# A change to a kernel

A Trainium2 kernel in Tile for eight cores. Each change is traced through the code before it is run; then its result is given, and at the end why.

## The inputs

From the reference program:

~~~python
kernel_name = 'mk_decoder_preln_d1_seqx_r8_98e815'
~~~

The reference program's inputs, by name, type and shape, before any split over the cores:

~~~text
x: bfloat16 [32, 128, 128]
ctx_1024: bfloat16 [32, 128, 128]
L0_attn_W_query: bfloat16 [128, 128]
L0_attn_W_key: bfloat16 [128, 128]
L0_attn_W_value: bfloat16 [128, 128]
L0_xattn_w_q: bfloat16 [128, 128]
L0_xattn_b_q: bfloat16 [128]
L0_xattn_w_k: bfloat16 [128, 128]
L0_xattn_b_k: bfloat16 [128]
L0_xattn_w_v: bfloat16 [128, 128]
L0_xattn_b_v: bfloat16 [128]
L0_xattn_w_o: bfloat16 [128, 128]
L0_xattn_b_o: bfloat16 [128]
L0_ffn_gate_w: bfloat16 [8, 128]
L0_ffn_w1: bfloat16 [8, 128, 512]
L0_ffn_b1: bfloat16 [8, 512]
L0_ffn_w2: bfloat16 [8, 512, 128]
L0_ffn_b2: bfloat16 [8, 128]
~~~

## The kernel

This version passes the check below. Parts that the changes do not touch are left out, as marked.

~~~python
import ml_dtypes
import numpy as np
from concourse import bass, mybir
from concourse.libnrt import PhysicalAddress, get_dma_mask_from_physical
from concourse.libnrt import logical_to_physical_core_id
BF = mybir.dt.bfloat16
F32 = mybir.dt.float32
I32 = mybir.dt.int32
ALU = mybir.AluOpType
ACT = mybir.ActivationFunctionType
AX = mybir.AxisListType
ENG = mybir.EngineType
P = 128
NB = 4
NE = 8
NF = 4
# ... lines 17 to 23 left out
def _consts():
    tok = np.arange(P)
    mask_kq = (tok[:, None] <= tok[None, :]).astype(np.float32)
    neg_qk = np.where(mask_kq.T > 0, 0.0, -1e9)
    hm = np.stack([((tok // 8) % 4 == r) for r in range(4)], axis=1).astype(np.float32)
    return np.concatenate([mask_kq, neg_qk, hm], axis=1).astype(ml_dtypes.bfloat16)
class Obj:
    pass
class Buf:
# ... lines 33 to 39 stand in the diff
        self.busy = busy or {}
        self.t0 = t0
    def op(self, eng, dur, fn, r=(), w=(), ready=0, mode="n", bias=0):
        i = len(self.ops)
        o = Obj()
        o.eng = eng if isinstance(eng, dict) else {eng: dur}
        o.fn, o.ready, o.mode, o.i, o.bias = fn, ready, mode, i, bias
        o.deps = set()
        o.bufs = {k for k in (*r, *w) if isinstance(k, Buf)}
        for k in o.bufs:
            k.left += 1
        for k in r:
            if k in self.last_w:
                o.deps.add(self.last_w[k])
        for k in w:
            if k in self.last_w:
                o.deps.add(self.last_w[k])
            o.deps |= self.readers.get(k, set())
        for k in w:
            self.last_w[k] = i
            self.readers[k] = set()
        for k in r:
            self.readers.setdefault(k, set()).add(i)
        o.deps.discard(i)
        self.ops.append(o)
        return i
# ... lines 66 to 72 left out
    def run(self, filler=None):
# ... lines 74 to 80 left out
        free = {e: self.t0 for e in "PADG"}
        slots = {k: [self.t0] * n for k, n in self.SLOTS.items()}
        mode = "n"
        left = {o.i for o in ops}
        waiting = {o.i: len(o.deps) for o in ops}
        ready = {o.i for o in ops if not o.deps}
        order = []
        while left:
            best = []
            for i in ready:
                o = ops[i]
                need = {}
                for bf in o.bufs:
                    if bf.slot is None:
                        need.setdefault(bf.kind, []).append(bf)
                tb = o.ready
                ok = True
                for k, v in need.items():
                    av = sorted(x for x in slots[k] if x is not None)
                    if len(av) < len(v):
                        ok = False
                        break
                    tb = max(tb, av[len(v) - 1])
                if not ok:
                    continue
                for e, dur in o.eng.items():
                    t = max(tb, free[e])
                    for d in o.deps:
                        t = max(t, ops[d].end + self.lat(ops[d].e, e))
                    dd = dur + (110 if e == "P" and o.mode != mode else 0)
                    best.append((t, t + dd, o.prio, i, e, dd))
            assert best, "no operation can run"
            mine = {}
            for c in best:
                if c[3] not in mine or c[1] < mine[c[3]][1]:
                    mine[c[3]] = c
            first = min(mine.values(), key=lambda c: (c[0], -c[2]))
            pick = first
            for c in mine.values():
                if c[4] == first[4] and c[2] > pick[2] and c[0] <= first[0] + 0.35 * first[5]:
                    pick = c
# ... lines 122 to 127 stand in the diff
            for bf in o.bufs:
                if bf.slot is None:
                    av = slots[bf.kind]
                    j = min((x, q) for q, x in enumerate(av) if x is not None)[1]
                    bf.slot, av[j] = j, None
                bf.left -= 1
                if bf.left == 0:
                    slots[bf.kind][bf.slot] = end + 150
            order.append(o)
            left.discard(i)
            ready.discard(i)
            for u in users[i]:
# ... lines 140 to 151 stand in the diff
    nc = tc.nc
    out = outs[0]
    bfc_d = nc.inline_tensor(_consts(), name="bfc")
    with (
        tc.sbuf_pool(name="const", bufs=1) as cp,
        tc.sbuf_pool(name="work", bufs=1) as wp,
        tc.psum_pool(name="psM", bufs=1) as pM,
    ):
        nc.scalar.preload_act_table_set("natural_log_exp_and_others")
        ident = cp.tile([P, P], BF, name="ident")
        nc.gpsimd.memset(ident[:], 0.0)
        nc.gpsimd.affine_select(
            out=ident[:], in_=ident[:], compare_op=ALU.not_equal, fill=1.0, base=0, pattern=[[-1, P]], channel_multiplier=1
        )
        ident = ident[:]
        x = cp.tile([P, NB, P], BF, name="x")
        ctx = cp.tile([P, NB, P], BF, name="ctx")
        xd = ins["x"].rearrange("b t d -> t b d")
        cd = ins["ctx_1024"].rearrange("b t d -> t b d")
        W = {}
        def ldw(eng, n):
            W[n] = cp.tile([P, P], BF, name=n)
            eng.dma_start(out=W[n][:], in_=ins[n][:, :])
        bfc = cp.tile([P, 2 * P + 4], BF, name="bfcs")
        cols = cp.tile([P, 2], BF, name="cols")
        gw = cp.tile([NE, P], BF, name="gw")
        b2 = cp.tile([NE, P], BF, name="b2")
        bo = cp.tile([1, P], BF, name="bo")
        nc.sync.dma_start(out=x[:, 0:1], in_=xd[:, 0:1])
        ldw(nc.scalar, "L0_attn_W_query")
# ... lines 182 to 195 left out
        mask = bfc[:, 0:P]
        neg = bfc[:, P : 2 * P]
        hm = bfc[:, 2 * P :]
# ... lines 199 to 201 left out
        w2 = cp.tile([P, NE, NF, P], BF, name="w2")
        w1d = ins["L0_ffn_w1"]
        def ldw1(e):
            nc.sync.dma_start(out=w1r[:, e : e + 2], in_=w1d[e : e + 2].rearrange("e d f -> d e f"))
            nc.sync.dma_start(out=w1l[:, e : e + 2], in_=w1d[e : e + 2, P - 1, :].unsqueeze(0).broadcast_to([P, 2, NF * P]))
        def ldw2(e):
            nc.sync.dma_start(out=w2[:, e : e + 4], in_=ins["L0_ffn_w2"][e : e + 4].rearrange("e (p a) h -> p e a h", a=NF))
# ... lines 209 to 215 left out
        dz = cp.tile([P, P], BF, name="dz")
        nc.vector.memset(dz[:], 0.0)
        ones = cp.tile([1, P], BF, name="ones")
        nc.vector.memset(ones[:], 1.0)
        onec = cp.tile([P, 1], BF, name="onec")
        nc.vector.memset(onec[:], 1.0)
        epst = cp.tile([P, 1], F32, name="epst")
        nc.vector.memset(epst[:], EPS)
        V1 = wp.tile([P, NB, P + 1], BF, name="V1")
        nc.vector.memset(V1[:, :, P:], 1.0)
        Vx = wp.tile([P, NB, 16, 9], BF, name="Vx")
        nc.vector.memset(Vx[:, :, :, 8:], 1.0)
        xn3 = wp.tile([P, NB, P], BF, name="xn3")
        nc.vector.memset(xn3[:, :, P - 1 :], 1.0)
        Rall = wp.tile([P, NB, 17], F32, name="Rall")
        xnT = wp.tile([P, NB, P], BF, name="xnT")
        G = wp.tile([P, NB, P], BF, name="G")
        x1 = wp.tile([P, NB, P], F32, name="x1")
        x2 = wp.tile([P, NB, P], F32, name="x2")
        QT = wp.tile([P, NB, P], BF, name="QT")
# ... lines 236 to 246 stand in the diff
        gwT = cp.tile([P, NE], BF, name="gwT")
        gwf = cp.tile([NE, 1], F32, name="gwf")
        gw2 = cp.tile([NE, P], BF, name="gw2")
        NR = NB * 17
        t1 = wp.tile([P, NR], F32, name="t1")
# ... lines 252 to 271 stand in the diff
            else:
                nc.vector.tensor_copy(o, i)
        CP128 = {"A": 158, "D": 131}
# ... lines 275 to 288 stand in the diff
        E_ = per("E", [16, P], BF)
        PT_ = per("PT", [16, P], BF)
        On_ = per("On", [16, 8], BF)
        OT_ = per("OT", [P], BF)
        t8_ = per("t8", [8], F32)
        nm_ = per("nm", [1], F32)
        ex_ = per("ex", [NE], F32)
        sm_ = per("sm", [1], F32)
        rr_ = per("rr", [1], F32)
        gg_ = per("gg", [NE], F32)
# ... lines 299 to 330 stand in the diff
                lambda e: nc.tensor.matmul(ap(m2)[:, :P], lhsT=xnT[:, b], rhs=W["L0_attn_W_value"][:], start=True, stop=True),
                r=[K("xnT")],
                w=[m2],
# ... lines 334 to 343 stand in the diff
            pl.op(
                "D",
                263,
                lambda e: nc.vector.scalar_tensor_tensor(out=x1[:, b], in0=ap(m4)[:, 0:P], scalar=r16, in1=xb, op0=ALU.mult, op1=ALU.add),
# ... lines 348 to 356 stand in the diff
                lambda e: nc.tensor.matmul(ap(m5)[:, :P], lhsT=W["L0_xattn_w_q"][:], rhs=xn2T_[b], start=True, stop=True),
                r=[K("xn2T")],
                w=[m5],
                ready=5400,
            )
            def qt(e):
                if e == "A":
                    nc.scalar.activation(QT[:, b], ap(m5)[:, :P], ACT.Identity, bias=bq8[:], scale=float(8**-0.5))
                else:
                    nc.vector.tensor_scalar(out=QT[:, b], in0=ap(m5)[:, :P], scalar1=float(8**-0.5), scalar2=bq8[:], op0=ALU.mult, op1=ALU.add)
# ... lines 367 to 376 stand in the diff
                        for r in range(4):
                            nc.tensor.matmul(
                                ap(sb[i])[:, r * P : (r + 1) * P],
                                lhsT=KTm[32 * j : 32 * j + 32, b, r],
                                rhs=QT[32 * j : 32 * j + 32, b],
# ... lines 382 to 388 stand in the diff
                    pl.op(
                        "A",
                        478,
                        lambda e, Ej=Ej, s=sb[i]: nc.scalar.activation(Ej.rearrange("p h q -> p (h q)"), ap(s), ACT.Exp),
# ... lines 393 to 434 stand in the diff
            pl.op("D", 69, lambda e: nc.vector.tensor_scalar(out=nm, in0=t8[:, 0:1], scalar1=-1.0, scalar2=None, op0=ALU.mult), r=[K("t8")], w=[K("nm")])
            pl.op(
                "A",
                244,
                lambda e: nc.scalar.activation(ex, ap(m)[:, :NE], ACT.Exp, bias=nm, scale=1.0, accum_out=sm),
                r=[m, K("nm")],
                w=[K("ex"), K("sm")],
            )
            pl.op("D", 75, lambda e: nc.vector.reciprocal(rr, sm), r=[K("sm")], w=[K("rr")])
            pl.op(
                "D",
                133,
                lambda e: nc.vector.scalar_tensor_tensor(out=gg, in0=ap(m)[:, :NE], scalar=t8[:, 1:2], in1=ex, op0=ALU.is_ge, op1=ALU.mult),
                r=[m, K("t8"), K("ex")],
# ... lines 449 to 458 stand in the diff
            K = lambda n: (n, b)
# ... lines 460 to 466 stand in the diff
                    for a in range(NF):
                        nc.tensor.matmul(ap(hp)[:, a * P : (a + 1) * P], lhsT=wv[:, a], rhs=xn3T[:, b], start=True, stop=True)
                pl.op("P", 4 * 68, f1, r=[K("xn3T"), ("w1", e_)], w=[hp])
                def relu(e, hp=hp, hT=hT):
                    hf = hT.rearrange("p a t -> p (a t)")
                    if e == "A":
                        nc.scalar.activation(hf, ap(hp), ACT.Relu)
                    else:
# ... lines 475 to 500 stand in the diff
                        lambda e, tk=tk: nc.gpsimd.tensor_tensor(out=tm[:, 0], in0=tm[:, 0], in1=tk, op=ALU.add),
# ... lines 502 to 529 stand in the diff
            pl.op("A", 158, lambda e: nc.scalar.activation(BT[:], ap(m)[:, :P], ACT.Copy, scale=float(P**-0.5)), r=[m], w=["BT"], bias=2000)
# ... lines 531 to 540 stand in the diff
                    lambda e, b=b, m=m: nc.tensor.matmul(ap(m)[:, :P], lhsT=W["L0_xattn_w_k"][:], rhs=ctxT[:, b], start=True, stop=True),
                    r=[K("ctxT")],
                    w=[m],
# ... lines 544 to 560 stand in the diff
                    lambda e, b=b, m2=m2: nc.tensor.matmul(ap(m2)[:, :P], lhsT=ctxT[:, b], rhs=W["L0_xattn_w_v"][:], start=True, stop=True),
                    r=[K("ctxT")],
                    w=[m2],
                )
# ... lines 565 to 573 stand in the diff
            pl.op("P", 2 * mm(P), bop, w=[m], ready=8000)
            pl.op("D", 198, lambda e: nc.vector.tensor_copy(bo2[:], ap(m)[0:1, :P]), r=[m], w=["bo2"])
            pl.op("D", 69, lambda e: nc.vector.tensor_copy(gwf[:], gw[:, P - 1 : P]), w=["gwf"], ready=8000)
# ... lines 577 to 585 stand in the diff
                    "G",
                    1105,
                    lambda e, e_=e_: nc.gpsimd.tensor_tensor(out=w1[: P - 1, e_], in0=w1r[: P - 1, e_], in1=w1l[: P - 1, e_], op=ALU.subtract),
                    w=[("w1", e_)],
                    ready=arr[e_ // 2],
                    bias=3000 - 300 * e_,
                )
        def plan_check(pl):
            Rf = Rall[:].rearrange("p b c -> p (b c)")
            rk = [("rx", b) for b in range(NB)] + [("R16", b) for b in range(NB)]
            pl.op("D", 110, lambda e: nc.vector.tensor_scalar(out=t1[:], in0=Rf, scalar1=LO, scalar2=None, op0=ALU.is_ge), r=rk, w=["t1"])
            pl.op(
                "D", 140, lambda e: nc.vector.scalar_tensor_tensor(out=t2[:], in0=Rf, scalar=HI, in1=t1[:], op0=ALU.is_le, op1=ALU.mult), r=rk + ["t1"], w=["t2"]
            )
            def red(e):
# ... lines 601 to 607 stand in the diff
        with tc.manual_schedule(engines=ALL):
            pl = Plan()
            plan_weights(pl)
            plan_ctx(pl)
            plan_small(pl)
            for b in range(NB):
                plan_attn(pl, b)
            for b in range(NB):
                plan_xattn(pl, b)
            for b in range(NB):
                plan_gates(pl, b)
            plan_check(pl)
            for b in PRE:
                plan_ffn(pl, b)
            pl.run(fill)
        okv = nc.values_load(oki[0:1, 0:1], min_val=0, max_val=P * NR)
        def exact(br):
            sb = {}
            for n, src in {"x": x, "xnT": xnT, "G": G, "V1": V1, "Vx": Vx, "KTm": KTm}.items():
                t = wp.tile([P] + list(src.shape[2:]), BF, name="s" + n)
                nc.vector.tensor_copy(t[:].unsqueeze(1), src[:, bass.ds(br, 1)])
                sb[n] = t
            def tile_(n, shape, dt):
                return wp.tile(shape, dt, name="z" + n)
            def ln(src, dst, n=P):
                st, mv, rs = tile_("st", [P, 6], F32), tile_("mv", [P, 2], F32), tile_("rs", [P, 1], F32)
                nc.vector.bn_stats(out=st[:], in_=src)
                nc.vector.bn_aggr(out=mv[:], in_=st[:])
                nc.scalar.activation(rs[:], mv[:, 1:2], ACT.Ln, bias=epst[:], scale=1.0)
# ... lines 637 to 645 stand in the diff
            nc.vector.tensor_reduce(out=m[:], in_=S0[:, :P], axis=AX.X, op=ALU.max, negate=True)
            nc.scalar.activation(Pt[:], S0[:, :P], ACT.Exp, bias=m[:], scale=1.0)
            tr(P1[:], Pt[:])
            nc.tensor.matmul(S0[:, : P + 1], lhsT=P1[:], rhs=sb["V1"][:], start=True, stop=True)
            r1 = tile_("r1", [P, 17], F32)
            x1s, x2s = tile_("x1", [P, P], F32), tile_("x2", [P, P], F32)
            nc.vector.reciprocal(r1[:, 16:17], S0[:, P : P + 1])
            nc.vector.scalar_tensor_tensor(out=x1s[:], in0=S0[:, 0:P], scalar=r1[:, 16:17], in1=sb["x"][:], op0=ALU.mult, op1=ALU.add)
            xns, xTs, QTs = tile_("xn", [P, P], BF), tile_("xT", [P, P], BF), tile_("QT", [P, P], BF)
            ln(x1s, xns)
# ... lines 656 to 664 stand in the diff
                        S0[:, r * P : (r + 1) * P], lhsT=QTs[32 * j : 32 * j + 32], rhs=sb["KTm"][32 * j : 32 * j + 32, r], start=True, stop=True
                    )
                nc.vector.tensor_tensor(out=Ss[:], in0=S0[:].rearrange("p (r k) -> p r k", r=4), in1=neg.unsqueeze(1).broadcast_to([P, 4, P]), op=ALU.add)
                nc.vector.tensor_reduce(out=mx[:], in_=Ss[:], axis=AX.X, op=ALU.max)
# ... lines 669 to 676 stand in the diff
            On, OT = tile_("On", [P, 16, 8], BF), tile_("OT", [P, P], BF)
            nc.vector.tensor_tensor(out=On[:], in0=O[:, :, 0:8], in1=r1[:, 0:16].unsqueeze(2).broadcast_to([P, 16, 8]), op=ALU.mult)
            tr(OT[:], On[:].rearrange("p h d -> p (h d)"))
            nc.tensor.matmul(S0[:, :P], lhsT=OT[:], rhs=W["L0_xattn_w_o"][:], start=True, stop=False)
            nc.tensor.matmul(S0[:, :P], lhsT=ones[:], rhs=bo2[:], start=False, stop=True)
            nc.vector.tensor_tensor(out=x2s[:], in0=S0[:, :P], in1=x1s[:], op=ALU.add)
            xn3s, xn3Ts = tile_("xn3", [P, P], BF), tile_("xn3T", [P, P], BF)
# ... lines 684 to 686 left out
            t8, ex, sm, gs = tile_("t8", [P, 8], F32), tile_("ex", [P, NE], F32), tile_("sm", [P, 1], F32), tile_("g", [P, NE], BF)
            nc.tensor.matmul(S0[:, :NE], lhsT=xn3Ts[:], rhs=gwT[:], start=True, stop=True)
            nc.vector.max(out=t8[:], in_=S0[:, :NE])
            nc.vector.tensor_scalar(out=m[:], in0=t8[:, 0:1], scalar1=-1.0, scalar2=None, op0=ALU.mult)
            nc.scalar.activation(ex[:], S0[:, :NE], ACT.Exp, bias=m[:], scale=1.0, accum_out=sm[:])
            nc.vector.reciprocal(sm[:], sm[:])
            nc.vector.scalar_tensor_tensor(out=ex[:], in0=S0[:, :NE], scalar=t8[:, 1:2], in1=ex[:], op0=ALU.is_ge, op1=ALU.mult)
            nc.vector.tensor_scalar(out=gs[:], in0=ex[:], scalar1=sm[:], scalar2=None, op0=ALU.mult)
            gTs = wp.tile([NE, P], BF, name="zgT")
            tr(gTs[:], gs[:])
            nc.tensor.matmul(S0[:, :P], lhsT=gTs[:], rhs=b2[:], start=True, stop=True)
# ... lines 698 to 703 stand in the diff
            w1e = wp.tile([P, NF * P], BF, name="w1e")
            w2e = wp.tile([P, NF, P], BF, name="w2e")
            ge = wp.tile([P, NPRE], F32, name="ge")
            nc.vector.tensor_copy(w1e[:].unsqueeze(1), w1[:, bass.ds(er, 1)])
            nc.vector.tensor_copy(w2e[:].unsqueeze(1), w2[:, bass.ds(er, 1)])
            nc.vector.tensor_copy(ge[:].unsqueeze(2), g[:, 0:NPRE, bass.ds(er, 1)])
# ... lines 710 to 719 stand in the diff
            tmp = wp.tile([P, NPRE, P], F32, name="tmpx")
            nc.vector.tensor_tensor(out=tmp[:], in0=yp, in1=ge[:].unsqueeze(2).broadcast_to([P, NPRE, P]), op=ALU.mult)
            nc.vector.tensor_tensor(out=acc, in0=acc, in1=tmp[:], op=ALU.add)
        with tc.If(okv != P * NR, preferred_fallthrough_block=False):
            with tc.For_i(0, NB) as br:
                exact(br)
            accx = wp.tile([P, NPRE, P], F32, name="accx")
            nc.vector.tensor_copy(accx[:], base[:, 0:NPRE])
            with tc.For_i(0, NE) as er:
                ffn_exact(er, accx[:])
            nc.vector.tensor_copy(ob[:, 0:NPRE], accx[:])
        recv = cp.tile([P, 8, NB, P], BF, name="recv")
        def send(cc, sem, b0, b1):
            nc.sync.dma_start(out=out[b0:b1].rearrange("b t d -> t b d"), in_=ob[:, b0:b1])
            for arm in tc.SwitchCoreId([ENG.Pool, ENG.SP]):
# ... lines 735 to 742 left out
                    for b in range(b0, b1):
                        nc.sync.dma_start(out=out[4:32].rearrange("(r b) t d -> t r b d", r=7)[:, :, b], in_=recv[:, 1:8, b])
                else:
                    pa_ = PhysicalAddress.from_phys(phys[0] % 128, node_id=arm.node_id_4)
                    cc.remote_dma(recv[:, rank, b0:b1], ob[:, b0:b1], remote_sem=sem, pid=pa_.pnc, routing_id=pa_.rid, dma_engine_mask=masks[rank])
        with tc.collective(replica_groups=[list(range(8))], shared_outs=[recv[:]], sems=1 + len(POST)) as cc:
            send(cc, cc.sems[0], 0, NPRE)
# ... lines 750 to 755 stand in the diff
~~~

## The check

Each version is built for the chip and then run in the instruction-level simulator with its race detector on. The run must end, and the outputs must be finite and agree with the reference within bounds. A version can fail by a data race, a semaphore race, a deadlock, NaN or inf, wrong values, a read of memory that it has not written, or a refusal by the build. The simulator fills memory that was never written with NaN and refuses most reads of bytes that still belong to an earlier tile. Tile gives a tile its slot at its first write; tiles of one tag take their slots in the order in which the code first writes them, while other ready work may be reordered; a deadlock over slots is found when the kernel is built. The race detector takes semaphore waits and drains, with what follows from them, as order. Queue order serves between TensorE's matmuls and transposes, except in the row-tile case below; on another engine it does not order a compute instruction's write after an earlier compute instruction's read, whatever the distance. It also counts as data races, when nothing orders them, two engines on one PSUM bank and 32-partition quadrant, reads included; two matmuls from different row tiles of one tiling mode into one bank and quadrant; and two Pool instructions in which different Q7 cores both read or both write the same 16 partitions, the cores being counted from each operand's start partition. A wait on an engine's compute instruction covers its earlier compute instructions. Most reads of SBUF or PSUM bytes last written under another tensor's name are refused, padding included.

## Change 1, to the kernel above

~~~diff
--- before.py
+++ after.py
@@ -33,7 +33,7 @@
     def __init__(self, kind):
         self.kind, self.slot, self.left = kind, None, 0
 class Plan:
-    SLOTS = {"S": 4, "T": 8, "M": 4, "Y": 2}
+    SLOTS = {"B": 8}
     def __init__(self, busy=None, t0=0.0):
         self.ops = []
         self.last_w, self.readers = {}, {}
@@ -122,6 +122,12 @@
             t, end, _, i, e, dd = pick
             o = ops[i]
             o.e, o.start, o.end = e, t, end
+            o.fill = []
+            if e == "P" and filler is not None and t - free[e] > 160:
+                av = [(x, q) for q, x in enumerate(slots["B"]) if x is not None and x < free[e] + 50]
+                if av:
+                    n = int((t - free[e] - 50) / (110 if t < 4300 else 62))
+                    o.fill.append((min(av)[1], t, min(n, 60)))
             free[e] = end
             if e == "P":
                 mode = o.mode
@@ -140,12 +146,10 @@
                 waiting[u] -= 1
                 if waiting[u] == 0:
                     ready.add(u)
-        pe_end = self.t0
         for o in order:
             if o.e == "P":
-                if filler is not None and o.start - pe_end > 160:
-                    filler(pe_end, o.start)
-                pe_end = max(pe_end, o.end)
+                for b, t, n in o.fill:
+                    filler(b, n)
             o.fn(o.e)
         return max(free.values())
 def kernel(tc, ins, outs):
@@ -236,11 +240,13 @@
         KTm = wp.tile([P, NB, 4, P], BF, name="KTm")
         xn3T = wp.tile([P, NB, P], BF, name="xn3T")
         g = wp.tile([P, NB, NE], BF, name="g")
+        gf = wp.tile([P, NB, NE], F32, name="gf")
         base = wp.tile([P, NB, P], F32, name="base")
         ob = wp.tile([P, NB, P], BF, name="ob")
         BT = cp.tile([P, P], BF, name="BT")
         wqkT = cp.tile([P, 2 * P], BF, name="wqkT")
         bq8 = cp.tile([P, 1], F32, name="bq8")
+        hmf = cp.tile([P, 4], F32, name="hmf")
         ctxT = cp.tile([P, NB, P], BF, name="ctxT")
         KT = cp.tile([P, NB, P], BF, name="KT")
         bo2 = cp.tile([1, P], BF, name="bo2")
@@ -252,20 +258,11 @@
         t2 = wp.tile([P, NR], F32, name="t2")
         cnt = wp.tile([P, 1], BF, name="cnt")
         oki = wp.tile([1, 1], I32, name="oki")
-        tbank = pM.tile([P, 8, P], BF, name="tbank")
-        mbank = [pM.tile([P, 512], F32, name=f"mbank{i}") for i in range(2)]
-        ybank = pM.tile([P, 2, 2, P], F32, name="ybank")
-        obank = [mbank[i][:, 260:404] for i in range(2)]
-        sbank = [pM.tile([P, 512], F32, name=f"sbank{i}") for i in range(4)]
-        dbank = mbank[1][:, 404:508]
+        banks = [pM.tile([P, 512], F32, name=f"bank{i}") for i in range(8)]
         def ap(bf):
-            if bf.kind == "T":
-                return tbank[:, bf.slot]
-            if bf.kind == "M":
-                return mbank[bf.slot % 2][:, bf.slot // 2 * 130 : bf.slot // 2 * 130 + 130]
-            if bf.kind == "Y":
-                return ybank[:, bf.slot]
-            return sbank[bf.slot][:]
+            return banks[bf.slot][:]
+        def apb(bf):
+            return banks[bf.slot][:, : P // 2].bitcast(BF)
         def copy(e, o, i):
             if e == "A":
                 nc.scalar.copy(o, i)
@@ -275,14 +272,15 @@
         CPF128 = {"A": 158, "D": 198}
         def mm(n):
             return 27 + 0.53 * n
-        def fill(t_from, t_to):
-            n = int((t_to - t_from - 40) / (110 if t_to < 4300 else 62))
-            for _ in range(min(n, 60)):
-                nc.tensor.matmul(dbank, lhsT=dz[:], rhs=dz[:, :104], start=True, stop=True)
+        def fill(b, n):
+            for _ in range(n):
+                nc.tensor.matmul(banks[b][:, :P], lhsT=dz[:], rhs=dz[:], start=True, stop=True)
         def per(name, shape, dt):
             t = wp.tile([P, NB] + shape, dt, name=name)
             return [t[:, b] for b in range(NB)]
-        st_, mv_, rs_ = per("st", [3, 6], F32), per("mv", [3, 2], F32), per("rs", [3], F32)
+        st_ = per("st", [3, 6], F32)
+        mv_ = wp.tile([P, NB, 3, 2], F32, name="mv")
+        rs_ = wp.tile([P, NB, 3], F32, name="rs")
         xn_ = per("xn", [2, P], BF)
         xn2T_ = per("xn2T", [P], BF)
         P1_ = per("P1", [P], BF)
@@ -299,32 +297,45 @@
         gT_ = wp.tile([NE, NB, P], BF, name="gT")
         hT_ = per("hT", [NE, NF, P], BF)
         tm_ = per("tm", [4, 2, P], F32)
-        def layernorm(pl, b, k, src, dst, rk, wk, n=P, ready=0, cost=256):
-            st, mv, rs = st_[b][:, k], mv_[b][:, k], rs_[b][:, k : k + 1]
-            pl.op("D", 202, lambda e: nc.vector.bn_stats(out=st, in_=src), r=[rk], w=[("st", b, k)], ready=ready)
-            pl.op("D", 75, lambda e: nc.vector.bn_aggr(out=mv, in_=st), r=[("st", b, k)], w=[("mv", b, k)])
-            pl.op("A", 188, lambda e: nc.scalar.activation(rs, mv[:, 1:2], ACT.Ln, bias=epst[:], scale=1.0), r=[("mv", b, k)], w=[("rs", b, k)])
-            pl.op("A", 94, lambda e: nc.scalar.activation(rs, rs, ACT.Exp, scale=-0.5), r=[("rs", b, k)], w=[("rs", b, k)])
-            pl.op(
-                "D",
-                cost,
-                lambda e: nc.vector.tensor_scalar(out=dst[:, 0:n], in0=src[:, 0:n], scalar1=mv[:, 0:1], scalar2=rs, op0=ALU.subtract, op1=ALU.mult),
-                r=[rk, ("mv", b, k), ("rs", b, k)],
-                w=[wk],
-            )
+        def layernorm(pl, bs, k, src, dst, rk, wk, n=P, ready=0, cost=256):
+            nb = len(bs)
+            for b in bs:
+                pl.op("D", 202, lambda e, b=b: nc.vector.bn_stats(out=st_[b][:, k], in_=src[:, b]), r=[(rk, b)], w=[("st", b, k)], ready=ready)
+            for b in bs:
+                pl.op("D", 75, lambda e, b=b: nc.vector.bn_aggr(out=mv_[:, b, k], in_=st_[b][:, k]), r=[("st", b, k)], w=[("mv", b, k)])
+            mvs = [("mv", b, k) for b in bs]
+            rss = [("rs", b, k) for b in bs]
+            rs = rs_[:, bs[0] : bs[-1] + 1, k]
+            pl.op("A", 188, lambda e: nc.scalar.activation(rs, mv_[:, bs[0] : bs[-1] + 1, k, 1], ACT.Ln, bias=epst[:], scale=1.0), r=mvs, w=rss)
+            pl.op("A", 94, lambda e: nc.scalar.activation(rs, rs, ACT.Exp, scale=-0.5), r=rss, w=rss)
+            for b in bs:
+                pl.op(
+                    "D",
+                    cost,
+                    lambda e, b=b: nc.vector.tensor_scalar(
+                        out=dst(b)[:, 0:n],
+                        in0=src[:, b, 0:n],
+                        scalar1=mv_[:, b, k, 0:1],
+                        scalar2=rs_[:, b, k : k + 1],
+                        op0=ALU.subtract,
+                        op1=ALU.mult,
+                    ),
+                    r=[(rk, b), ("mv", b, k), ("rs", b, k)],
+                    w=[(wk, b)],
+                )
         def transpose1(pl, dst, src, rk, wk):
-            t = Buf("T")
-            pl.op("P", mm(P), lambda e: nc.tensor.transpose(ap(t), src, ident), r=[rk, "ident"], w=[t])
-            pl.op(CP128, 0, lambda e: copy(e, dst, ap(t)), r=[t], w=[wk])
+            t = Buf("B")
+            pl.op("P", mm(P), lambda e: nc.tensor.transpose(apb(t), src, ident), r=[rk, "ident"], w=[t])
+            pl.op(CP128, 0, lambda e: copy(e, dst, apb(t)), r=[t], w=[wk])
         def plan_attn(pl, b):
             K = lambda n: (n, b)
             xb = x[:, b]
-            layernorm(pl, b, 0, xb, xn_[b][:, 0], K("x"), K("xn"), ready=2070 if b == 0 else 3650, cost=223)
+            if b < 2:
+                layernorm(pl, [0] if b == 0 else [1, 2, 3], 0, x, lambda b: xn_[b][:, 0], "x", "xn", ready=2070 if b == 0 else 3650, cost=223)
             transpose1(pl, xnT[:, b], xn_[b][:, 0], K("xn"), K("xnT"))
-            m = Buf("M")
+            m, m2 = Buf("B"), Buf("B")
             pl.op("P", mm(P), lambda e: nc.tensor.matmul(ap(m)[:, :P], lhsT=BT[:], rhs=xnT[:, b], start=True, stop=True), r=[K("xnT"), "BT"], w=[m])
             pl.op(CPF128, 0, lambda e: copy(e, G[:, b], ap(m)[:, :P]), r=[m], w=[K("G")])
-            m2 = Buf("M")
             pl.op(
                 "P",
                 mm(P),
@@ -334,10 +345,10 @@
                 ready=3900,
             )
             pl.op(CPF128, 0, lambda e: copy(e, V1[:, b, 0:P], ap(m2)[:, :P]), r=[m2], w=[K("V1")])
-            m3 = Buf("M")
+            m3 = Buf("B")
             pl.op("P", mm(P), lambda e: nc.tensor.matmul(ap(m3)[:, :P], lhsT=G[:, b], rhs=xnT[:, b], start=True, stop=True), r=[K("G"), K("xnT")], w=[m3])
             pl.op("A", 158, lambda e: nc.scalar.activation(P1_[b], ap(m3)[:, :P], ACT.Exp), r=[m3], w=[K("P1")])
-            m4 = Buf("M")
+            m4 = Buf("B")
             pl.op("P", mm(P), lambda e: nc.tensor.matmul(ap(m4)[:, : P + 1], lhsT=P1_[b], rhs=V1[:, b], start=True, stop=True), r=[K("P1"), K("V1")], w=[m4])
             r16 = Rall[:, b, 16:17]
             pl.op("D", 77, lambda e: nc.vector.reciprocal(r16, ap(m4)[:, P : P + 1]), r=[m4], w=[K("R16")])
@@ -348,9 +359,9 @@
                 r=[m4, K("R16"), K("x")],
                 w=[K("x1")],
             )
-            layernorm(pl, b, 1, x1[:, b], xn_[b][:, 1], K("x1"), K("xn2"))
+            layernorm(pl, [b], 1, x1, lambda b: xn_[b][:, 1], "x1", "xn2")
             transpose1(pl, xn2T_[b], xn_[b][:, 1], K("xn2"), K("xn2T"))
-            m5 = Buf("M")
+            m5 = Buf("B")
             pl.op(
                 "P",
                 mm(P),
@@ -367,10 +378,11 @@
             pl.op({"A": 251, "D": 260}, 0, qt, r=[m5, "bq8"], w=[K("QT")])
         def plan_xattn(pl, b):
             K = lambda n: (n, b)
-            Ov = obank[b % 2].rearrange("p (h d) -> p h d", h=16)
-            OK = ("O", b % 2)
+            OK = Buf("B")
+            def Ov():
+                return ap(OK)[:, : 16 * 9].rearrange("p (h d) -> p h d", h=16)
             for jj in range(2):
-                sb = [Buf("S"), Buf("S")]
+                sb = [Buf("B"), Buf("B")]
                 def qk(e, jj=jj, sb=sb):
                     for i in range(2):
                         j = 2 * jj + i
@@ -382,7 +394,7 @@
                                 start=True,
                                 stop=True,
                             )
-                pl.op("P", 8 * 68, qk, r=[K("QT"), K("KTm")], w=sb, mode="q")
+                pl.op("P", 8 * 68, qk, r=[K("QT")] + [("KTm", r) for r in range(4)], w=sb, mode="q")
                 for i in range(2):
                     j = 2 * jj + i
                     Ej, Pj = E_[b][:, 4 * j : 4 * j + 4], PT_[b][:, 4 * j : 4 * j + 4]
@@ -393,42 +405,42 @@
                         r=[sb[i]],
                         w=[K(("E", j))],
                     )
-                    pl.op(
-                        "D",
-                        335,
-                        lambda e, Ej=Ej, Pj=Pj: nc.vector.tensor_tensor(out=Pj, in0=Ej, in1=mask.unsqueeze(1).broadcast_to([P, 4, P]), op=ALU.mult),
-                        r=[K(("E", j))],
-                        w=[K(("PT", j))],
-                        ready=5200,
-                    )
+                    def msk(e, Ej=Ej, Pj=Pj):
+                        if e == "D":
+                            nc.vector.tensor_tensor(out=Pj, in0=Ej, in1=mask.unsqueeze(1).broadcast_to([P, 4, P]), op=ALU.mult)
+                        else:
+                            nc.gpsimd.affine_select(
+                                out=Pj, in_=Ej, compare_op=ALU.is_ge, fill=0.0, base=0, pattern=[[0, 4], [1, P]], channel_multiplier=-1
+                            )
+                    pl.op({"D": 335, "G": 560}, 0, msk, r=[K(("E", j))], w=[K(("PT", j))], ready=5200)
             def pv(e, j):
                 for h in range(4 * j, 4 * j + 4):
-                    nc.tensor.matmul(Ov[:, h], lhsT=PT_[b][:, h], rhs=Vx[:, b, h], start=True, stop=True)
+                    nc.tensor.matmul(Ov()[:, h], lhsT=PT_[b][:, h], rhs=Vx[:, b, h], start=True, stop=True)
             for j in range(4):
                 pl.op("P", 110, lambda e, j=j: pv(e, j), r=[K(("PT", j)), K("Vx")] + ([OK] if j else []), w=[OK] if j == 0 else [K(("Oj", j))])
             rx = Rall[:, b, 0:16]
             ojs = [K(("Oj", j)) for j in range(1, 4)]
-            pl.op("D", 90, lambda e: nc.vector.reciprocal(rx, Ov[:, :, 8]), r=[OK] + ojs, w=[K("rx")])
+            pl.op("D", 90, lambda e: nc.vector.reciprocal(rx, Ov()[:, :, 8]), r=[OK] + ojs, w=[K("rx")])
             On = On_[b]
             pl.op(
                 "D",
                 202,
-                lambda e: nc.vector.tensor_tensor(out=On, in0=Ov[:, :, 0:8], in1=rx.unsqueeze(2).broadcast_to([P, 16, 8]), op=ALU.mult),
+                lambda e: nc.vector.tensor_tensor(out=On, in0=Ov()[:, :, 0:8], in1=rx.unsqueeze(2).broadcast_to([P, 16, 8]), op=ALU.mult),
                 r=[OK, K("rx")] + ojs,
                 w=[K("On")],
             )
             transpose1(pl, OT_[b], On.rearrange("p h d -> p (h d)"), K("On"), K("OT"))
-            m = Buf("M")
+            m = Buf("B")
             def wo(e):
                 nc.tensor.matmul(ap(m)[:, :P], lhsT=OT_[b], rhs=W["L0_xattn_w_o"][:], start=True, stop=False)
                 nc.tensor.matmul(ap(m)[:, :P], lhsT=ones[:], rhs=bo2[:], start=False, stop=True)
             pl.op("P", 2 * mm(P), wo, r=[K("OT"), "bo2"], w=[m], ready=5700)
             pl.op("D", 202, lambda e: nc.vector.tensor_tensor(out=x2[:, b], in0=ap(m)[:, :P], in1=x1[:, b], op=ALU.add), r=[m, K("x1")], w=[K("x2")])
-            layernorm(pl, b, 2, x2[:, b], xn3[:, b], K("x2"), K("xn3"), n=P - 1)
+            layernorm(pl, [b], 2, x2, lambda b: xn3[:, b], "x2", "xn3", n=P - 1)
             transpose1(pl, xn3T[:, b], xn3[:, b], K("xn3"), K("xn3T"))
         def plan_gates(pl, b):
             K = lambda n: (n, b)
-            m = Buf("M")
+            m = Buf("B")
             t8, nm, ex, sm, rr, gg = t8_[b], nm_[b], ex_[b], sm_[b], rr_[b], gg_[b]
             pl.op("P", 40, lambda e: nc.tensor.matmul(ap(m)[:, :NE], lhsT=xn3T[:, b], rhs=gwT[:], start=True, stop=True), r=[K("xn3T"), "gwT"], w=[m])
             pl.op("D", 77, lambda e: nc.vector.max(out=t8, in_=ap(m)[:, :NE]), r=[m], w=[K("t8")])
@@ -449,10 +461,11 @@
                 w=[K("gg")],
             )
             pl.op("D", 130, lambda e: nc.vector.tensor_scalar(out=g[:, b], in0=gg, scalar1=rr, scalar2=None, op0=ALU.mult), r=[K("gg"), K("rr")], w=[K("g")])
-            t = Buf("T")
-            pl.op("P", mm(P), lambda e: nc.tensor.transpose(ap(t)[:NE], g[:, b], ident), r=[K("g")], w=[t])
-            pl.op(CP128, 0, lambda e: copy(e, gT_[:, b], ap(t)[:NE]), r=[t], w=[K("gT")])
-            m2 = Buf("M")
+            pl.op("G", 110, lambda e: nc.gpsimd.tensor_copy(gf[:, b], g[:, b]), r=[K("g")], w=[K("gf")])
+            t = Buf("B")
+            pl.op("P", mm(P), lambda e: nc.tensor.transpose(apb(t)[:NE], g[:, b], ident), r=[K("g")], w=[t])
+            pl.op(CP128, 0, lambda e: copy(e, gT_[:, b], apb(t)[:NE]), r=[t], w=[K("gT")])
+            m2 = Buf("B")
             pl.op("P", mm(P), lambda e: nc.tensor.matmul(ap(m2)[:, :P], lhsT=gT_[:, b], rhs=b2[:], start=True, stop=True), r=[K("gT")], w=[m2])
             pl.op("D", 202, lambda e: nc.vector.tensor_tensor(out=base[:, b], in0=ap(m2)[:, :P], in1=x2[:, b], op=ALU.add), r=[m2, K("x2")], w=[K("base")])
         def plan_ffn(pl, b, last=False):
@@ -460,7 +473,7 @@
             tm = tm_[b]
             y = None
             for e_ in range(NE):
-                hp = Buf("S")
+                hp = Buf("B")
                 wv = w1[:, e_].rearrange("p (m a) -> p a m", a=NF)
                 hT = hT_[b][:, e_]
                 def f1(e, hp=hp, wv=wv):
@@ -475,26 +488,48 @@
                         nc.vector.tensor_scalar(out=hf, in0=ap(hp), scalar1=0.0, scalar2=None, op0=ALU.max)
                 pl.op({"A": 478, "D": 598}, 0, relu, r=[hp], w=[K(("hT", e_))])
                 k = e_ // 2
-                if e_ % 2 == 0:
-                    y = Buf("Y")
-                def f2(e, y=y, hT=hT, e_=e_):
+                if last or e_ % 2 == 0:
+                    y = Buf("B")
+                yo = 0 if last else e_ % 2 * P
+                def f2(e, y=y, hT=hT, e_=e_, yo=yo):
                     for a in range(NF):
-                        nc.tensor.matmul(ap(y)[:, e_ % 2], lhsT=hT[:, a], rhs=w2[:, e_, a], start=(a == 0), stop=(a == NF - 1))
+                        nc.tensor.matmul(ap(y)[:, yo : yo + P], lhsT=hT[:, a], rhs=w2[:, e_, a], start=(a == 0), stop=(a == NF - 1))
                 pl.op("P", 4 * 68, f2, r=[K(("hT", e_)), ("w2", e_ // 4)], w=[y])
+                if last:
+                    dst = ob[:, b] if e_ == NE - 1 else tm[:, 0, 0]
+                    acc = base[:, b] if e_ == 0 else tm[:, 0, 0]
+                    pl.op(
+                        "D",
+                        263,
+                        lambda e, y=y, e_=e_, dst=dst, acc=acc: nc.vector.scalar_tensor_tensor(
+                            out=dst, in0=ap(y)[:, :P], scalar=gf[:, b, e_ : e_ + 1], in1=acc, op0=ALU.mult, op1=ALU.add
+                        ),
+                        r=[y, K("gf"), K("base"), K(("tm", 0))],
+                        w=[K(("tm", 0))] if e_ < NE - 1 else [K("ob")],
+                    )
+                    continue
                 if e_ % 2 == 0:
                     continue
                 gv = g[:, b, e_ - 1 : e_ + 1].unsqueeze(2).broadcast_to([P, 2, P])
                 tk = tm[:, k]
-                pl.op("D", 335, lambda e, tk=tk, y=y, gv=gv: nc.vector.tensor_tensor(out=tk, in0=ap(y), in1=gv, op=ALU.mult), r=[y, K("g")], w=[K(("tm", k))])
+                pl.op(
+                    "D",
+                    335,
+                    lambda e, tk=tk, y=y, gv=gv: nc.vector.tensor_tensor(
+                        out=tk, in0=ap(y)[:, : 2 * P].rearrange("p (u d) -> p u d", u=2), in1=gv, op=ALU.mult
+                    ),
+                    r=[y, K("g")],
+                    w=[K(("tm", k))],
+                )
                 if k == 0:
                     pl.op(
-                        {"G": 409, "D": 202},
-                        0,
-                        lambda e: (nc.gpsimd if e == "G" else nc.vector).tensor_tensor(out=tm[:, 0, 0], in0=tm[:, 0, 0], in1=base[:, b], op=ALU.add),
+                        "G",
+                        409,
+                        lambda e: nc.gpsimd.tensor_tensor(out=tm[:, 0, 0], in0=tm[:, 0, 0], in1=base[:, b], op=ALU.add),
                         r=[K("base"), K(("tm", 0))],
                         w=[K(("tm", 0))],
                     )
-                elif k < 3:
+                else:
                     pl.op(
                         "G",
                         679,
@@ -502,28 +537,21 @@
                         r=[K(("tm", 0)), K(("tm", k))],
                         w=[K(("tm", 0))],
                     )
-                else:
-                    pl.op(
-                        "D",
-                        335,
-                        lambda e, tk=tk: nc.vector.tensor_tensor(out=tk, in0=tm[:, 0], in1=tk, op=ALU.add),
-                        r=[K(("tm", 0)), K(("tm", k))],
-                        w=[K(("tm", k))],
-                    )
-                    pl.op(
-                        "D",
-                        202,
-                        lambda e, tk=tk: nc.vector.tensor_tensor(out=ob[:, b], in0=tk[:, 0], in1=tk[:, 1], op=ALU.add),
-                        r=[K(("tm", k))],
-                        w=[K("ob")],
-                    )
+            if not last:
+                pl.op(
+                    "G",
+                    409,
+                    lambda e: nc.gpsimd.tensor_tensor(out=ob[:, b], in0=tm[:, 0, 0], in1=tm[:, 0, 1], op=ALU.add),
+                    r=[K(("tm", 0))],
+                    w=[K("ob")],
+                )
         def plan_weights(pl):
-            t, t_ = Buf("T"), Buf("T")
-            pl.op("P", mm(P), lambda e: nc.tensor.transpose(ap(t), W["L0_attn_W_query"][:], ident), r=["ident"], w=[t], ready=2600, bias=2000)
-            pl.op("P", mm(P), lambda e: nc.tensor.transpose(ap(t_), W["L0_attn_W_key"][:], ident), r=["ident"], w=[t_], ready=2830, bias=2000)
-            pl.op(CP128, 0, lambda e: copy(e, wqkT[:, :P], ap(t)), r=[t], w=["wqT"], bias=2000)
-            pl.op(CP128, 0, lambda e: copy(e, wqkT[:, P:], ap(t_)), r=[t_], w=["wkT"], bias=2000)
-            m = Buf("M")
+            t, t_ = Buf("B"), Buf("B")
+            pl.op("P", mm(P), lambda e: nc.tensor.transpose(apb(t), W["L0_attn_W_query"][:], ident), r=["ident"], w=[t], ready=2600, bias=2000)
+            pl.op("P", mm(P), lambda e: nc.tensor.transpose(apb(t_), W["L0_attn_W_key"][:], ident), r=["ident"], w=[t_], ready=2830, bias=2000)
+            pl.op(CP128, 0, lambda e: copy(e, wqkT[:, :P], apb(t)), r=[t], w=["wqT"], bias=2000)
+            pl.op(CP128, 0, lambda e: copy(e, wqkT[:, P:], apb(t_)), r=[t_], w=["wkT"], bias=2000)
+            m = Buf("B")
             pl.op(
                 "P", mm(P), lambda e: nc.tensor.matmul(ap(m)[:, :P], lhsT=wqkT[:, :P], rhs=wqkT[:, P:], start=True, stop=True), r=["wqT", "wkT"], w=[m], bias=2000
             )
@@ -531,10 +559,10 @@
         def plan_ctx(pl):
             for b in range(NB):
                 K = lambda n, b=b: (n, b)
-                t = Buf("T")
-                pl.op("P", mm(P), lambda e, b=b, t=t: nc.tensor.transpose(ap(t), ctx[:, b], ident), r=["ident"], w=[t], ready=4800)
-                pl.op(CP128, 0, lambda e, b=b, t=t: copy(e, ctxT[:, b], ap(t)), r=[t], w=[K("ctxT")])
-                m = Buf("M")
+                t = Buf("B")
+                pl.op("P", mm(P), lambda e, b=b, t=t: nc.tensor.transpose(apb(t), ctx[:, b], ident), r=["ident"], w=[t], ready=4800)
+                pl.op(CP128, 0, lambda e, b=b, t=t: copy(e, ctxT[:, b], apb(t)), r=[t], w=[K("ctxT")])
+                m = Buf("B")
                 pl.op(
                     "P",
                     mm(P),
@@ -544,17 +572,7 @@
                     ready=5000,
                 )
                 pl.op(CPF128, 0, lambda e, b=b, m=m: copy(e, KT[:, b], ap(m)[:, :P]), r=[m], w=[K("KT")])
-                pl.op(
-                    "D",
-                    335,
-                    lambda e, b=b: nc.vector.tensor_tensor(
-                        out=KTm[:, b], in0=KT[:, b].unsqueeze(1).broadcast_to([P, 4, P]), in1=hm.unsqueeze(2).broadcast_to([P, 4, P]), op=ALU.mult
-                    ),
-                    r=[K("KT")],
-                    w=[K("KTm")],
-                    ready=5200,
-                )
-                m2 = Buf("M")
+                m2 = Buf("B")
                 pl.op(
                     "P",
                     mm(P),
@@ -565,9 +583,18 @@
                 pl.op(
                     CPF128, 0, lambda e, b=b, m2=m2: copy(e, Vx[:, b, :, 0:8], ap(m2)[:, :P].rearrange("p (h d) -> p h d", h=16)), r=[m2], w=[K("Vx")]
                 )
+            pl.op("D", 71, lambda e: nc.vector.tensor_copy(hmf[:], hm), w=["hmf"], ready=5300)
+            for r in range(4):
+                pl.op(
+                    "D",
+                    263,
+                    lambda e, r=r: nc.vector.tensor_scalar(out=KTm[:, :, r], in0=KT[:], scalar1=hmf[:, r : r + 1], scalar2=None, op0=ALU.mult),
+                    r=["hmf"] + [("KT", b) for b in range(NB)],
+                    w=[("KTm", r)],
+                )
         def plan_small(pl):
             pl.op("D", 69, lambda e: nc.vector.tensor_scalar(out=bq8[:], in0=cols[:, 0:1], scalar1=float(8**-0.5), scalar2=None, op0=ALU.mult), w=["bq8"], ready=6000)
-            m = Buf("M")
+            m = Buf("B")
             def bop(e):
                 nc.tensor.matmul(ap(m)[0:1, :P], lhsT=cols[:, 1:2], rhs=W["L0_xattn_w_o"][:], start=True, stop=False)
                 nc.tensor.matmul(ap(m)[0:1, :P], lhsT=ones[0:1, 0:1], rhs=bo[:], start=False, stop=True)
@@ -577,9 +604,9 @@
             pl.op(
                 "D", 163, lambda e: nc.vector.tensor_scalar(out=gw2[:], in0=gw[:], scalar1=gwf[:], scalar2=None, op0=ALU.subtract), r=["gwf"], w=["gw2"]
             )
-            t = Buf("T")
-            pl.op("P", 30, lambda e: nc.tensor.transpose(ap(t)[:, :NE], gw2[:], ident[:NE, :NE]), r=["gw2"], w=[t])
-            pl.op("D", 69, lambda e: nc.vector.tensor_copy(gwT[:], ap(t)[:, :NE]), r=[t], w=["gwT"])
+            t = Buf("B")
+            pl.op("P", 30, lambda e: nc.tensor.transpose(apb(t)[:, :NE], gw2[:], ident[:NE, :NE]), r=["gw2"], w=[t])
+            pl.op("D", 69, lambda e: nc.vector.tensor_copy(gwT[:], apb(t)[:, :NE]), r=[t], w=["gwT"])
             arr = {0: 7800, 1: 9500, 2: 12800, 3: 14500}
             for e_ in range(NE):
                 pl.op(
@@ -601,7 +628,7 @@
                 with nc.allow_low_precision("counts up to 68 are exact in bf16"):
                     nc.vector.tensor_reduce(out=cnt[:], in_=t2[:], axis=AX.X, op=ALU.add)
             pl.op("D", 140, red, r=["t2"], w=["cnt"])
-            m = Buf("M")
+            m = Buf("B")
             pl.op("P", 30, lambda e: nc.tensor.matmul(ap(m)[0:1, 0:1], lhsT=cnt[:], rhs=onec[:], start=True, stop=True), r=["cnt"], w=[m])
             pl.op("D", 69, lambda e: nc.vector.tensor_copy(oki[:], ap(m)[0:1, 0:1]), r=[m], w=["oki"])
         ALL = {ENG.PE, ENG.Activation, ENG.DVE, ENG.Pool}
@@ -637,9 +664,10 @@
                 nc.scalar.activation(rs[:], rs[:], ACT.Exp, scale=-0.5)
                 nc.vector.tensor_scalar(out=dst[:, 0:n], in0=src[:, 0:n], scalar1=mv[:, 0:1], scalar2=rs[:], op0=ALU.subtract, op1=ALU.mult)
             def tr(dst, src):
-                nc.tensor.transpose(tbank[: src.shape[1], 0], src, ident)
-                nc.vector.tensor_copy(dst, tbank[: src.shape[1], 0])
-            S0 = sbank[0]
+                tb = banks[2][: src.shape[1], : P // 2].bitcast(BF)
+                nc.tensor.transpose(tb, src, ident)
+                nc.vector.tensor_copy(dst, tb)
+            S0 = banks[0]
             nc.tensor.matmul(S0[:, :P], lhsT=sb["xnT"][:], rhs=sb["G"][:], start=True, stop=True)
             m = tile_("m1", [P, 1], F32)
             Pt, P1 = tile_("Pt", [P, P], BF), tile_("P1", [P, P], BF)
@@ -656,9 +684,10 @@
             tr(xTs[:], xns[:])
             nc.tensor.matmul(S0[:, :P], lhsT=W["L0_xattn_w_q"][:], rhs=xTs[:], start=True, stop=True)
             nc.scalar.activation(QTs[:], S0[:, :P], ACT.Identity, bias=bq8[:], scale=float(8**-0.5))
-            O = sbank[1][:, :144].rearrange("p (h d) -> p h d", h=16)
+            O = banks[1][:, :144].rearrange("p (h d) -> p h d", h=16)
             PT = tile_("PT", [P, 4, P], BF)
             Ss, Px, mx = tile_("Ss", [P, 4, P], F32), tile_("Px", [P, 4, P], BF), tile_("mx", [P, 4], F32)
+            tb4 = banks[3][:, : 2 * P].bitcast(BF).rearrange("p (r q) -> p r q", r=4)
             for j in range(4):
                 for r in range(4):
                     nc.tensor.matmul(
@@ -669,8 +698,8 @@
                 nc.vector.tensor_tensor(out=Ss[:], in0=Ss[:], in1=mx[:].unsqueeze(2).broadcast_to([P, 4, P]), op=ALU.subtract)
                 nc.scalar.activation(Px[:], Ss[:], ACT.Exp)
                 for r in range(4):
-                    nc.tensor.transpose(tbank[:, r], Px[:, r], ident)
-                nc.vector.tensor_copy(PT[:], tbank[:, 0:4])
+                    nc.tensor.transpose(tb4[:, r], Px[:, r], ident)
+                nc.vector.tensor_copy(PT[:], tb4)
                 for r in range(4):
                     nc.tensor.matmul(O[:, 4 * j + r], lhsT=PT[:, r], rhs=sb["Vx"][:, 4 * j + r], start=True, stop=True)
             nc.vector.reciprocal(r1[:, 0:16], O[:, :, 8])
@@ -698,6 +727,7 @@
             nc.vector.tensor_tensor(out=x2s[:], in0=S0[:, :P], in1=x2s[:], op=ALU.add)
             nc.vector.tensor_copy(xn3T[:, bass.ds(br, 1)], xn3Ts[:].unsqueeze(1))
             nc.vector.tensor_copy(g[:, bass.ds(br, 1)], gs[:].unsqueeze(1))
+            nc.vector.tensor_copy(gf[:, bass.ds(br, 1)], gs[:].unsqueeze(1))
             nc.vector.tensor_copy(base[:, bass.ds(br, 1)], x2s[:].unsqueeze(1))
         NPRE = len(PRE)
         def ffn_exact(er, acc):
@@ -710,10 +740,10 @@
             hT = wp.tile([P, NF, NPRE * P], BF, name="shT")
             wv = w1e[:].rearrange("p (m a) -> p a m", a=NF)
             for a in range(NF):
-                hp = sbank[a]
+                hp = banks[a]
                 nc.tensor.matmul(hp[:, : NPRE * P], lhsT=wv[:, a], rhs=xn3T[:, 0:NPRE].rearrange("p b t -> p (b t)"), start=True, stop=True)
                 nc.scalar.activation(hT[:, a], hp[:, : NPRE * P], ACT.Relu)
-            yp = ybank[:].rearrange("p u v d -> p (u v) d")[:, :NPRE]
+            yp = banks[4][:].rearrange("p (u d) -> p u d", u=4)[:, :NPRE]
             for b in range(NPRE):
                 for a in range(NF):
                     nc.tensor.matmul(yp[:, b], lhsT=hT[:, a, b * P : (b + 1) * P], rhs=w2e[:, a], start=(a == 0), stop=(a == NF - 1))
@@ -750,6 +780,6 @@
             for i, b in enumerate(POST):
                 with tc.manual_schedule(engines=ALL):
                     pl = Plan(t0=50000)
-                    plan_ffn(pl, b)
+                    plan_ffn(pl, b, last=b == NB - 1)
                     pl.run()
                 send(cc, cc.sems[1 + i], b, b + 1)
~~~

### Trace

1. Hunks in order.
 - `SLOTS`: the four kinds become `{"B": 8}`.
 - `run`: a P operation behind a long enough gap gets in `o.fill` a bank and a count chosen at planning time. The emission loop calls `filler(b, n)`.
 - New tiles `gf` [128,4,8] F32 and `hmf` [128,4] F32.
 - `tbank`, `mbank`, `ybank`, `sbank` become `banks[0..7]`, each [128,512] F32. `ap` gives a whole bank; `apb` gives its first 64 words as 128 bf16.
 - `mv_` and `rs_` become single tiles. `layernorm` takes a list of batches, with Ln and Exp batched.
 - Attention: batches 1 to 3 share one first layernorm.
 - Cross attention: O becomes a `Buf`, and the mask may run on G through `affine_select`.
 - Gates: a G copy `g` to `gf`.
 - FFN: the last adds move to G, with a separate `last` form for batch 3.
 - `KTm` is made per r over all batches with `hmf`.
 - The exact path uses `banks[0..4]` and also writes `gf`. The POST call passes `last`.

2. Space. The old PSUM was `tbank` 8×128×2 = 2 KiB, two `mbank`, `ybank` 2×2×128×4 = 2 KiB and four `sbank`: 8 banks. The new one is 8×512×4, again 8 banks, which fills PSUM exactly. SBUF grows by 128 + 16 bytes per partition plus padding. Every printed `Buf("S"/"T"/"M"/"Y")` is replaced, and no printed use of the old bank names survives.

3. Does a bank change owner too early? `bf.left` counts every operation that names the Buf; `slots[...][bf.slot] = end + 150` runs only when it reaches 0. For a transpose buffer: write leaves 1, copy leaves 0. For O: four `pv` operations, `rx` and `On` make 6, and each names `OK` in `r` or `w`. For `y` in the non-last form: two `f2` and one multiply, 3. Since `order.append(o)` follows pick order, the new owner is emitted after the last reader of the old one. The slot number stays on the Buf after release, so the lambdas read it correctly at emission. `Ov()` is called late for that reason.

4. Is the emitted order enough for bank conflicts? All accesses go to one named tile per bank, and Tile serializes two engines on the same bank of one tensor, whatever the columns. So a transpose into `[:, :64]` after a DVE read of columns 128 to 255 of that bank still waits. No data race here.

5. Can a filler hit a live bank? The candidates are `x is not None and x < free[e] + 50`, taken before `o` allocates. A bank of value `None` is live and excluded. The fill is emitted directly before `o.fn`, at a list position after all operations picked earlier. If `o` takes the same bank, its write follows the fill on TensorE in queue order. With a gap above 160, n = int(more than 110 / 110) is at least 1. `dz` is zeroed and [128,128], and the output `[:, :P]` matches. The POST plans pass no filler, so their lists stay empty.

6. Row tiles. `qk` for jj=0 writes row tiles 0 and 1 into two different Bufs; both slots are taken at once (`len(av) < len(v)`), so two banks. Could a later `qk` with row tile 2 or 3 land in the bank of row tile 0 unordered? The bank is free only after the Exp on A has read it, so the next TensorE write there waits on A, and A waited on the first `qk`. With a fill between, the fill takes that wait and the later `qk` sits behind it; fill and `qk` are in different tiling modes (128 rows against 32). The K=8 and K=1 matmuls are likewise followed by a D or A read before reuse. Closed.

7. Accumulation bits. The Trainium skill's PSUM page says that `first_mm` clears the bits of the whole bank in the written quadrants. In `wo`, the start=True and start=False matmuls are emitted inside one function, with no other writer in that bank. In `f2`, four matmuls for the even expert finish before the odd expert's start=True; only bits are cleared and the columns 0 to 127 keep their data. `pv` has 16 complete one-matmul groups in disjoint columns. A bf16 transpose never accumulates, and 128 or 8 contiguous elements from word 0 form aligned pairs.

8. Can slots deadlock, "no operation can run"? Most Bufs are freed by readers that need no new bank. O is held across batches: at most 4, leaving 4, and `qk` needs 2. `y` waits for the odd expert's `hp` and for `g`. The gate matmul needs `gwT` (its load modelled at 8000), while `w1[0]` needs 7800 + 1105, so gates are ready before FFN work. Expert e of every PRE batch opens together as `w1` arrives, about one `y` per batch, and batch b's O is gone before its `y` exists. Eight banks held by half-filled `y` or by O would be needed; for `y`, the arrival order of experts keeps them to a few. The exact priorities are in omitted lines, so a small doubt remains.

9. Layernorm. For k=0, calls are [0] then [1,2,3]; the writes ("xn",0..3) are entered before the transposes of their batches. `rs_[:, 1:4, 0]` is [128,3], as is `mv_[:, 1:4, 0, 1]`; `bias=epst[:]` is [128,1]. Each `rs` element is written by Ln, then Exp in place, then read as `rs_[:, b, k : k + 1]`. Lambdas bind `b=b`; `bs` and `rs` are per call. `out=dst(b)[:, 0:n]` with n = 127 keeps the ones column of `xn3`. Values agree.

10. Mask on G. The expression is q − p ≥ 0 for `pattern=[[0, 4], [1, P]]`, multiplier −1; p is the key since `lhsT=KTm`. `mask_kq` is 1 where key ≤ query. `ident` uses the same convention: keep where true, else fill. Operands are SBUF, so GpSimd is legal. All Pool operands start at partition 0, so cores meet their own 16 partitions.

11. `KTm`. `KTm[:, :, r] = KT[:] * hmf[:, r]` equals the old product. `hmf` is copied from `hm`, and its key orders the four multiplies. `qk` now depends on all four ("KTm", r). For DVE the scalar and the input both start in quadrant 0.

12. FFN. Non-last: tm0 = y·g, base added to half 0, then tm1, tm2, tm3 added on G, then halves summed into `ob`. All chain through ("tm",0). Last: e=0 gives y·g + base into tm; e=1..6 accumulate; e=7 writes `ob`. One PSUM input only. Does anything write `gf[:, 3]` first? The gates loop covers all four b, with the G copy after `g`; the conditional path refreshes it. Same-engine dependencies on D and on G receive Tile's waits.

13. Exact path. S0 is bank 0, O bank 1, `tr` bank 2, `tb4` bank 3 with 256 words = 512 bf16 = 4×128. `ffn_exact` uses banks 0 to 3 and 4, and `yp` takes `[:NPRE]` of 4. Each region is written before it is read, and shapes agree.

14. Weighing. No fault was found. The riskiest new access is the filler matmul into a bank chosen from the shared pool; the condition `x is not None`, together with emission just before the operation picked with it, closes it. The remaining doubts are the greedy slot planning in step 8 and the `bitcast` view. The forecast is that the version passes.

Verdict before the run: it passes the check (chance of passing: 86 in 100).

### Result

The version passed the check.

## Why change 1 passed

A near version read memory that it had not written, or went out of bounds:

~~~text
concourse.bass_interp.WorkerFailure: Worker process crashed during simulation: 1 (exit code 1), 2 (exit code 1)
Worker 1 raised RuntimeError: Attempt to read data for sbuf tensor tm_220 (id: 76) accessed memory that's uninitialized
(The other workers' errors are in this exception's `raised`, and on stderr.)
~~~

From that version to this one:

~~~diff
--- before.py
+++ after.py
@@ -538,11 +538,12 @@
                         w=[K(("tm", 0))],
                     )
-            pl.op(
-                "G",
-                409,
-                lambda e: nc.gpsimd.tensor_tensor(out=ob[:, b], in0=tm[:, 0, 0], in1=tm[:, 0, 1], op=ALU.add),
-                r=[K(("tm", 0))],
-                w=[K("ob")],
-            )
+            if not last:
+                pl.op(
+                    "G",
+                    409,
+                    lambda e: nc.gpsimd.tensor_tensor(out=ob[:, b], in0=tm[:, 0, 0], in1=tm[:, 0, 1], op=ALU.add),
+                    r=[K(("tm", 0))],
+                    w=[K("ob")],
+                )
         def plan_weights(pl):
             t, t_ = Buf("B"), Buf("B")
~~~

The version holds because the `last` form of `plan_ffn` skips the final pair add. In that form each expert accumulates into one half only: `dst = ob[:, b] if e_ == NE - 1 else tm[:, 0, 0]`. Experts 0 to 6 write `tm[:, 0, 0]`, expert 7 writes `ob[:, b]`, and `continue` bypasses the multiply that would fill both halves of `tk`. So `tm[:, 0, 1]` of batch 3's slice is written by no operation of this form.

The near version issued the G add `in0=tm[:, 0, 0], in1=tm[:, 0, 1]` for every batch. Its message, a read of uninitialized `tm_220`, fits that read. The message names the tensor but not the instruction, but the guard on this add is the only difference between the two versions, and the guarded version passed, so the read that the guard removes is the refused one. `if not last:` removes the read, and with it a second write of `ob[:, b]` over the finished result (not run separately).

For the other batches the add stays sound: `out=tk` with a `[P, 2, P]` product writes both halves, and the key `("tm", 0)` orders the chain.

The rule that decides it is the check's: most reads of memory that the version has not written are refused, this one among them, which the message shows. The shared pool is kept right by `slots[bf.kind][bf.slot] = end + 150`, run only when `bf.left == 0`, and by `if x is not None` for the filler.

On a chip. No chip run of this version is shown, and a pass in the simulator leaves that open.

The trace in hindsight. The forecast was right. Steps 3 to 6 close the shared pool soundly. Step 12 walked the last form, giving e=0 to e=7 correctly, but never asked whether `tm[:, 0, 1]` is written there or quoted `if not last:`, the line that the near version lacked. Step 14 therefore named the filler as the riskiest access and missed the read that failed next door. Step 8 rested on left-out priority lines and on a guess that "the arrival order of experts keeps them to a few"; the result settles that the planner finishes for this kernel. It also settles the `bitcast` view left open in step 14, as far as the build and the simulator go.

To carry over. When a change adds a special form of a loop that accumulates into only part of a scratch tile, check every statement after the loop that still reads the whole tile, and find the guard that skips it.
